# A change to a kernel

A Trainium2 kernel in raw Bass. Each change is traced through the code before it is run; then its result is given, and at the end why.

## The inputs

From the reference program:

~~~python
kernel_name = 'mk_adaln_attn_ffn_d1_seqx_r8_3fd736'
~~~

The reference program's inputs, by name, type and shape:

~~~text
x: float32 [4, 256, 256]
cond_2048: float32 [4, 256]
L0_cond_W_ih: float32 [256, 768]
L0_cond_W_hh: float32 [256, 768]
L0_cond_b_ih: float32 [768]
L0_cond_b_hh: float32 [768]
L0_attn_Wq: float32 [256, 2048]
L0_attn_bq: float32 [2048]
L0_attn_Wk: float32 [256, 2048]
L0_attn_bk: float32 [2048]
L0_attn_Wv: float32 [256, 2048]
L0_attn_bv: float32 [2048]
L0_attn_Wo: float32 [2048, 256]
L0_attn_bo: float32 [256]
L0_cond2_W_emb: float32 [256, 512]
L0_cond2_b_emb: float32 [512]
L0_cond2_g_norm: float32 [256]
L0_cond2_W_qkv: float32 [256, 768]
L0_cond2_g_q: float32 [16]
L0_cond2_g_k: float32 [16]
L0_cond2_W_out: float32 [256, 256]
L0_ffn_gate_w: float32 [16, 256]
L0_ffn_expert_gate_up: float32 [16, 352, 256]
L0_ffn_expert_down: float32 [16, 256, 176]
L0_ffn_shared_gate_up: float32 [1408, 256]
L0_ffn_shared_down: float32 [256, 704]
L0_ffn_shared_gate_vec: float32 [1, 256]
~~~

## The kernel

This version passes the check below. Parts that the changes do not touch are left out, as marked.

~~~python
from contextlib import ExitStack
import numpy as np
import concourse.bass as bass
from concourse import mybir
P = 128
F32 = mybir.dt.float32
F32R = mybir.dt.float32r
FP16 = mybir.dt.float16
ACT = mybir.ActivationFunctionType
ALU = mybir.AluOpType
AX = mybir.AxisListType
B, T, D = 4, 256, 256
J = D // P
NT = B * T
TILES = NT // P
HALF = 512
H2, DH2 = 16, 16
TC = T // P
# ... lines 19 to 22 left out
QB = T // H1
LEADING = 2 * QB
LATE = 2
class Count:
    def __init__(self, sem):
        self.sem, self.n = sem, 0
# ... lines 29 to 40 left out
def ahead(nc, stack, tag, shapes, sems, place=None):
    tensors = cut(place, shapes.values()) if place is not None else [
        stack.enter_context(nc.sbuf_tensor(f"{n}_{tag}", s, F32)) for n, s in shapes.items()]
    held = dict(zip(shapes, tensors))
    for name in sems:
        held[name] = stack.enter_context(nc.semaphore(f"{name}_{tag}"))
    return held
def gru_block(nc, dram, wq, gruT, QT, load_ahead):
    WS, HS = 32.0, 16.0
    GS = WS * HS
    with ExitStack() as ctx:
        def sb(name, shape, dt=F32):
            return ctx.enter_context(nc.sbuf_tensor(name, shape, dt))
        def sem(name):
            return ctx.enter_context(nc.semaphore(name))
# ... lines 56 to 67 left out
        bias = sb("bias_rows", [P, 4 * D], FP16)
        const = sb("const", [P, B * QB], FP16)
        condT = sb("condT", [P, J, B])
# ... lines 71 to 84 left out
        wq_one, wq_ready, g_one, g_ready = sem("wq_one"), sem("wq_ready"), sem("g_one"), sem("g_ready")
# ... lines 86 to 90 left out
        add, times = new_scan[:, 0:24], new_scan[:, 24:48]
# ... lines 92 to 348 left out
def attention_block(nc, dram, held, wq, gruT, QT, x1, load_ahead):
    scale = float(DH1) ** -0.5
    units = H1 * B
    with ExitStack() as ctx:
        def sb(name, shape, dt=F32):
            return ctx.enter_context(nc.sbuf_tensor(name, shape, dt))
        def sem(name):
            return ctx.enter_context(nc.semaphore(name))
        mask, ident, bo, wkv, wo = held["mask"], held["ident"], held["bo"], held["wkv"], held["wo"]
# ... lines 358 to 361 left out
        probs = sb("probs", [P, 2, 3 * P])
# ... lines 363 to 378 left out
        rsum = sb("rsum", [P, 2, TC])
        rinv = sb("rinv", [P, 2, TC])
# ... lines 381 to 391 left out
        qh_ready, s_psum, k_psum, v_psum, t_psum, o_psum, op_done = (sem(n) for n in (
            "qh_ready", "s_psum", "k_psum", "v_psum", "t_psum", "o_psum", "op_done"))
        k_ready, v_ready, pT_ready, oT_hi_ready, oT_ready = (sem(n) for n in (
            "k_ready", "v_ready", "pT_ready", "oT_hi_ready", "oT_ready"))
        max_ready, nmax_ready, exp_done, rinv_ready, p_ready, x1_ready = (sem(n) for n in (
            "max_ready", "nmax_ready", "exp_done", "rinv_ready", "p_ready", "x1_ready"))
# ... lines 398 to 447 left out
            def score_unit(par, b, bank):
                for tc in range(TC):
                    mm = pe.matmul(bank[:, tc * P:(2 * tc + 1) * P],
                                   qh[:, par, b, tc * P:(tc + 1) * P],
                                   kh[:, par, b, 0:(tc + 1) * P], start=True, stop=True)
                mm.then_inc(s_psum, 1)
# ... lines 454 to 533 left out
        def _(act):
# ... lines 535 to 559 left out
            def head(i, h, par, last):
                for b in range(B):
# ... lines 562 to 572 left out
                    nc.scalar.activation(oT_hi[:], OB[:, 0:T], ACT.Identity,
                                         bias=wo[:, par, D:D + 1]).then_inc(oT_hi_ready, 1)
            heads(act, head)
        @block.vector
        def _(dve):
# ... lines 578 to 591 left out
            def maxima(n, par, bank):
                dve.wait_ge(s_psum, n + 1)
                nc.vector.memset(waiter[:], 0.0)
                for tc in range(TC):
                    c = slice(tc * P, (2 * tc + 1) * P)
                    a = nc.vector.tensor_tensor_reduce(
                        out=logits[:, par, c], in0=bank[:, c], in1=mask[:, c], scale=scale,
                        scalar=-3.0e38, op0=ALU.add, op1=ALU.max, accum_out=rmax[:, par, tc:tc + 1])
                a.then_inc(max_ready, 1)
                dve.wait_ge(max_ready, n + 1)
                nc.vector.tensor_scalar(nmax[:, par, :], rmax[:, par, :], -1.0, None,
                                        ALU.mult).then_inc(nmax_ready, 1)
            def inverse(n, par):
                dve.wait_ge(exp_done, n + 1)
                nc.vector.reciprocal(rinv[:, par, :], rsum[:, par, :]).then_inc(rinv_ready, 1)
# ... lines 607 to 610 left out
            def head(i, h, par, last):
                for b in range(B):
# ... lines 613 to 616 left out
                    dve.wait_ge(t_psum, u + 1)
# ... lines 618 to 622 left out
                    nc.vector.scalar_tensor_tensor(out=oT_lo[:], in0=OB[:, 0:T],
                                                   scalar=wo[:, par, D:D + 1],
                                                   in1=oT_hi[:].bitcast(F32), op0=ALU.add,
                                                   op1=ALU.subtract).then_inc(oT_ready, 1)
# ... lines 627 to 637 left out
        def _(pool):
            def query(h, par):
                if isinstance(h, int):
                    src = QT[:, h + 2].rearrange("p b r c -> p b (r c)")
                else:
                    src = QT[:, bass.ds(h + 2, 1)].rearrange("p o b r c -> p (o b) (r c)")
                nc.gpsimd.tensor_copy(qh[:, par], src).then_inc(qh_ready, 1)
            def weights(n, par):
                pool.wait_ge(rinv_ready, n + 1)
# ... lines 647 to 652 left out
            def split(raw, hi, lo, loaded, count, written, n, done):
                pool.wait_ge(loaded, count)
                nc.gpsimd.tensor_tensor(waiter_p[:], raw[0:1, 0:1], raw[0:1, 0:1], ALU.add)
                nc.gpsimd.tensor_copy(hi, raw).then_inc(written, 1)
                pool.wait_ge(written, n)
                nc.gpsimd.tensor_tensor(lo, raw, hi.bitcast(F32), ALU.subtract).then_inc(done, 1)
# ... lines 659 to 668 left out
            def head(i, h, par, last):
                for b in range(B):
# ... lines 671 to 674 left out
                    if b == 2 and not isinstance(h, int):
                        split_key(par, 16 * i + 32, h + 2)
                    if b == 3 and not last:
                        split_out(1 - par, 16 * (i + par) + 16, h + 2)
# ... lines 679 to 706 stand in the diff
        ss = sb("ss", [P, TILES])
        rms = sb("rms", [P, TILES])
# ... lines 709 to 750 stand in the diff
        @block.tensor
        def _(pe):
# ... lines 753 to 916 stand in the diff
                                               accum_out=ss[:, i:i + 1]).then_inc(ss_ready, 1)
            dve.wait_ge(emb_act, 4)
            nc.vector.tensor_scalar(gain[:].rearrange("p j b -> p (j b)"),
                                    emb[:, 0:J, :].rearrange("p j b -> p (j b)"), 1.0, None,
                                    ALU.add).then_inc(gain_ready, 1)
            dve.wait_ge(gain_ready, 1)
            for j in range(J):
                a = nc.vector.tensor_scalar(gain[:, j, :], gain[:, j, :], gnorm[:, j:j + 1], None,
                                            ALU.mult)
            a.then_inc(gain_ready, 1)
            dve.wait_ge(rms_ready, 1)
            nc.vector.reciprocal(rstd[:], rms[:]).then_inc(rstd_ready, 1)
            dve.wait_ge(rstd_ready, 1)
# ... lines 930 to 1044 stand in the diff
def ffn_loads(sp, dram, a):
    sp.dma_start(a["gw"][:], dram["gw"]).then_inc(a["w_in"], 16)
    sp.dma_start(a["ident"][:], dram["ident"]).then_inc(a["w_in"], 16)
    sp.dma_start(a["wf"][:, 0], dram["wf"][0]).then_inc(a["wf_in0"], 16)
    sp.dma_start(a["wf"][:, 1], dram["wf"][1]).then_inc(a["wf_in1"], 16)
def ffn_block(nc, dram, held, x1, yT, out):
# ... lines 1051 to 1053 left out
    with ExitStack() as ctx:
        def sb(name, shape, dt=F32):
            return ctx.enter_context(nc.sbuf_tensor(name, shape, dt))
        def sem(name):
            return ctx.enter_context(nc.semaphore(name))
        gw, ident = held["gw"], held["ident"]
        wf = held["wf"]
# ... lines 1061 to 1066 left out
        mx = sb("mxr", [P, TILES])
# ... lines 1068 to 1089 left out
        w_in, wf_in = held["w_in"], (held["wf_in0"], held["wf_in1"])
        y_hi_ready, y_lo_ready = sem("y_hi_ready"), sem("y_lo_ready")
        lg_psum, chain, exps, cw_ready, ct_psum, ct_done, es_done = (sem(n) for n in (
# ... lines 1093 to 1100 left out
        t_psum, fin_ready, stored = (sem(n) for n in (
# ... lines 1102 to 1105 left out
        def _(sp):
# ... lines 1107 to 1111 left out
            out_rows = out.rearrange("(i p) d -> p i d", p=P)
# ... lines 1113 to 1118 left out
        def _(pe):
# ... lines 1120 to 1138 left out
            def product(dst, par, c0, hf, ready):
                n = 0
                for j in range(J):
                    cols = slice((c0 + j) * P, (c0 + j + 1) * P)
# ... lines 1143 to 1147 left out
            def summed(par, hf):
                for m in range(J):
                    cols = slice((4 + m) * P, (5 + m) * P)
# ... lines 1151 to 1282 left out
        def _(pool):
# ... lines 1284 to 1290 left out
            with pool.Fori(0, NCH // 2) as i:
                for par in range(2):
# ... lines 1293 to 1295 left out
                    nc.gpsimd.tensor_tensor(waiter[:], wf[0:1, par, 0:1], wf[0:1, par, 0:1], ALU.add)
                    for cols, written, ready in ((slice(0, 4 * P), hi_written, gu_ready),
# ... lines 1298 to 1303 left out
                        nc.gpsimd.tensor_tensor(w_lo[:, par, cols], wf[:, par, cols],
                                                w_hi[:, par, cols].bitcast(F32),
                                                ALU.subtract).then_inc(ready, 1)
def program(nc, dram, out):
    with ExitStack() as late:
        def sb(stack, name, shape):
            return stack.enter_context(nc.sbuf_tensor(name, shape, F32))
# ... lines 1311 to 1314 left out
        with ExitStack() as early:
            gruT = sb(early, "gruT", [P, J, B, LEADING + T])
            QT = sb(early, "QT", [P, 2 + H1, B, QB, H1])
# ... lines 1318 to 1321 left out
        yT = sb(late, "yT", [P, J, NT])
# ... lines 1323 to 1325 left out
def laid_out(x, cond_2048, L0_cond_W_ih, L0_cond_W_hh, L0_cond_b_ih, L0_cond_b_hh, **w):
    def rows_in(a):
        return np.ascontiguousarray(a.reshape(J, P, -1).transpose(1, 0, 2))
    def cols(a):
        return np.ascontiguousarray(a.reshape(-1, P).T)
    def heads_of(w):
        return w.reshape(J, P, H1, DH1).transpose(2, 1, 0, 3).reshape(H1, P, J * DH1)
    tri = np.where(np.tri(P, dtype=bool), 0.0, -1e30).astype(np.float32)
    d = {
# ... lines 1335 to 1348 left out
        "condT": rows_in(cond_2048.T), "ident": np.eye(P, dtype=np.float32),
    }
    def hidden(gu, shared):
        a = np.concatenate([gu.reshape(E * INTER, D), shared])
        return np.concatenate([a, np.zeros((NCH * P - HID, D), a.dtype)])
# ... lines 1354 to 1357 left out
    owner = np.minimum(np.arange(NCH * P) // INTER, E)
    owner[HID:] = -1
    rows = np.where(np.arange(P) < 64, np.arange(P) % 32, P)
    select = (owner[None, :] == rows[:, None]).astype(np.float32)
    d.update({
        "wemb": rows_in(w["L0_cond2_W_emb"]), "bemb": cols(w["L0_cond2_b_emb"]),
        "gnorm": cols(w["L0_cond2_g_norm"]), "wqkv": rows_in(w["L0_cond2_W_qkv"]),
# ... lines 1365 to 1371 stand in the diff
                              down.reshape(NCH, P, D),
                              select.reshape(P, NCH, P).transpose(1, 0, 2)], 2),
    })
    return {k: np.ascontiguousarray(a) for k, a in d.items()}
def kernel(**inputs):
    import concourse.bacc as bacc
    from concourse.bass_utils import run_bass_kernel_spmd
    arrays = laid_out(**{k: np.asarray(v) for k, v in inputs.items()})
    nc = bacc.Bacc("TRN2", target_bir_lowering=False, num_devices=1)
    dram = {n: nc.dram_tensor(f"in_{n}", a.shape, F32, kind="ExternalInput").ap()
            for n, a in arrays.items()}
    out = nc.dram_tensor("out", [NT, D], F32, kind="ExternalOutput").ap()
# ... lines 1384 to 1386 left out
~~~

## The check

Each version is built for the chip and then run in the instruction-level simulator with its race detector on. The run must end, and the outputs must be finite and agree with the reference within bounds. A version can fail by a data race, a semaphore race, a deadlock, NaN or inf, wrong values, a read of memory that it has not written, or a refusal by the build. The simulator fills memory that was never written with NaN and refuses most reads of bytes that still belong to an earlier tile.

## Change 1, to the kernel above

~~~diff
--- before.py
+++ after.py
@@ -679,28 +679,32 @@
                     if not (last and b == B - 1):
                         weights(u + 1, (b + 1) % 2)
             heads(pool, head)
-ADALN_LOADS = ("wemb", "bemb", "gnorm", "condT", "wqkv", "gqk", "wout", "ident", "parity")
+ADALN_LOADS = ("wemb", "bemb", "gnorm", "condT", "wqkv", "gqk", "wout", "ident")
 def adaln_buffers(nc, stack, place):
     return ahead(nc, stack, "adaln", {
         "wemb": [P, J, 2 * D], "bemb": [P, 4], "gnorm": [P, J], "condT": [P, J, B],
-        "wqkv": [P, J, 3 * D], "gqk": [P, 2 * D], "wout": [P, J, D], "ident": [P, P],
-        "parity": [P, 2]}, ("w_in",), place)
+        "wqkv": [P, J, 3 * D], "gqk": [P, 2 * D], "wout": [P, J, D], "ident": [P, P]},
+        ("w_in",), place)
 def adaln_loads(sp, dram, a):
     for name in ADALN_LOADS:
         sp.dma_start(a[name][:], dram[name]).then_inc(a["w_in"], 16)
 def adaln_block(nc, dram, held, x1, yT, load_ahead):
     eps, scale = 1e-6, float(DH2) ** -0.5
-    PAIRS = TILES * H2 // 2
-    RUN = 2 * TC + 1
-    LEAD, PPT = 3, H2 // 2
+    UNIT = 64.0
+    SLOT, WIDE = DH2, 4 * DH2
+    HP = H2 // 2
+    QUADS = B * H2 // 4
+    LEAD = 5
+    ROT = 5
     with ExitStack() as ctx:
         def sb(name, shape, dt=F32):
             return ctx.enter_context(nc.sbuf_tensor(name, shape, dt))
         def sem(name):
             return ctx.enter_context(nc.semaphore(name))
         wemb, bemb, gnorm, condT = held["wemb"], held["bemb"], held["gnorm"], held["condT"]
-        wqkv, gqk, wout = held["wqkv"], held["gqk"], held["wout"]
-        ident, parity = held["ident"], held["parity"]
+        wqkv, gqk, wout, ident = held["wqkv"], held["gqk"], held["wout"], held["ident"]
+        ident16 = sb("ident16", [P, P], FP16)
+        g_both = sb("g_both", [P, D])
         emb = sb("emb", [P, 4, B])
         gain = sb("gain", [P, J, B])
         epst = sb("epst", [P, 1])
@@ -709,42 +713,70 @@
         rstd = sb("rstd", [P, TILES])
         xn = sb("xn", [P, TILES, D])
         xnT = sb("xnT", [P, J, NT])
-        qk = sb("qk", [P, TILES, 2 * D])
+        qk = sb("qk", [P, 2, 2 * D])
         sq = sb("sq", [P, 2, 2 * D])
-        ss2 = sb("ss2", [P, TILES, 32])
-        rms2 = sb("rms2", [P, TILES, 32])
-        rstd2 = sb("rstd2", [P, TILES, 32])
-        v = sb("v", [P, TILES, H2 // 2, 2, 2, DH2])
-        qT_hi, qT_lo = (sb(f"qT_{part}", [P, J, NT], F32R) for part in ("hi", "lo"))
-        kT_hi, kT_lo = (sb(f"kT_{part}", [P, J, B, 2, T], F32R) for part in ("hi", "lo"))
-        mx = sb("mx", [P, 4, 2])
-        nmx = sb("nmx", [P, 4, 2])
-        rsum = sb("rsum2", [P, TILES, H2])
-        rinv = sb("rinv2", [P, TILES, H2])
-        probs = sb("probs2", [P, 4, 2, T])
-        pT = sb("pT", [P, 4, HALF])
+        ss2 = sb("ss2", [P, TILES, 2 * H2])
+        rms2 = sb("rms2", [P, TILES, 2 * H2])
+        rstd2 = sb("rstd2", [P, TILES, 2 * H2])
+        v = sb("v", [P, TILES, H2, 2 * DH2])
+        q_rows = sb("q_rows", [P, TILES, H2, WIDE], FP16)
+        k_rows = sb("k_rows", [P, TILES, H2, WIDE], FP16)
+        qT = sb("qT", [P, HP, NT], FP16)
+        kT = sb("kT", [P, HP, NT], FP16)
+        mx = sb("mx", [P, TILES, H2])
+        pT = sb("pT", [P, 2, 4, TC, T])
+        o_raw = sb("o_raw", [P, 2, T])
+        rinv = sb("rinv2", [P, 2, TC, 4])
+        o = sb("o", [P, TILES, D])
         oT = sb("oT2", [P, J, NT])
-        bk = [ctx.enter_context(nc.psum_tensor(f"cb{i}", [P, HALF], F32)) for i in range(8)]
+        bk = [ctx.enter_context(nc.psum_tensor(f"cb{i}", [P, HALF], F32)) for i in range(7)]
+        turn = ctx.enter_context(nc.psum_tensor("turn", [P, 2 * HALF], FP16))
         w_in = held["w_in"]
         emb_psum, emb_act, gain_ready = (sem(n) for n in ("emb_psum", "emb_act", "gain_ready"))
+        eps_ready, ident_ready, pads, g_ready = (sem(n) for n in (
+            "eps_ready", "ident_ready", "pads", "g_ready2"))
         ss_ready, rms_ready, rstd_ready, xn_ready = (sem(n) for n in (
             "ss_ready", "rms_ready", "rstd_ready", "xn_ready"))
-        xt_psum, xt_done, qk_psum, qk_done, v_psum, v_done = (sem(n) for n in (
-            "xt_psum", "xt_done", "qk_psum2", "qk_done", "v_psum2", "v_done"))
-        sq_ready, ss2_ready, rms2_ready, rstd2_ready, qn_dve, qn_pool, qn_part = (sem(n) for n in (
-            "sq_ready", "ss2_ready", "rms2_ready", "rstd2_ready", "qn_dve", "qn_pool", "qn_part"))
-        qn_part_pool = sem("qn_part_pool")
-        t_psum, tq_done, tk_done = sem("t_psum2"), sem("tq_done"), sem("tk_done")
-        tq_hi, tk_hi = sem("tq_hi"), sem("tk_hi")
-        sc_psum, mx_ready, nmx_ready, exp_done = (sem(n) for n in (
-            "sc_psum", "mx_ready", "nmx_ready", "exp_done2"))
-        tr_psum, pt_dve, pt_act, pv_done = (sem(n) for n in (
-            "tr_psum", "pt_dve", "pt_act", "pv_done"))
-        v_zero, rinv_ready, norm_done, ot_done, y_psum, y_done = (sem(n) for n in (
-            "v_zero", "rinv_ready2", "norm_done", "ot_done2", "y_psum", "y_done"))
+        xt_psum, xt_done, qk_psum, v_psum, v_done = (sem(n) for n in (
+            "xt_psum", "xt_done", "qk_psum2", "v_psum2", "v_done"))
+        sq_ready, ss2_ready, rms2_ready, rstd2_ready, qk_ready = (sem(n) for n in (
+            "sq_ready", "ss2_ready", "rms2_ready", "rstd2_ready", "qk_ready2"))
+        kg_ready, q_hi, k_hi, q_lo, k_lo = (sem(n) for n in ("kg_ready", "q_hi", "k_hi", "q_lo", "k_lo"))
+        qt_psum, qt_done, kt_psum, kt_done = (sem(n) for n in ("qt_psum", "qt_done", "kt_psum", "kt_done"))
+        sc_psum, mx_done, shift_hi, shift_lo = (sem(n) for n in (
+            "sc_psum", "mx_done", "shift_hi", "shift_lo"))
+        q2_psum, q2_done, ct_psum, exp_done = (sem(n) for n in (
+            "q2_psum", "q2_done", "ct_psum2", "exp_done2"))
+        pv_psum, raw_done, ot_psum, rinv_ready, norm_done = (sem(n) for n in (
+            "pv_psum", "raw_done", "ot_psum", "rinv_ready2", "norm_done"))
+        yo_psum, yo_done, y_psum, y_done = (sem(n) for n in ("yo_psum", "yo_done", "y_psum", "y_done"))
         block = ctx.enter_context(nc.Block())
         def tile_cols(i):
             return slice(i * P, (i + 1) * P)
+        def batch_cols(b):
+            return slice(b * T, (b + 1) * T)
+        def slots(rows, i):
+            return rows[:, i].rearrange("p h (s d) -> p h s d", d=DH2)
+        def heads_of(columns):
+            return columns.rearrange("p (h d) -> p h d", d=DH2)
+        score_units = [(i, q) for i in range(TILES) for q in range(H2 // 4)]
+        weight_units = [(b, hp) for b in range(B) for hp in range(HP)]
+        lead = 2 * LEAD
+        order = [("score", n) for n in range(lead)]
+        for g in range(QUADS):
+            for n in (2 * g, 2 * g + 1):
+                order.append(("weight", n))
+                if n + lead < len(score_units):
+                    order.append(("score", n + lead))
+        uses = [(kind, 2 * n + e) for kind, n in order for e in range(2)]
+        place = {use: n for n, use in enumerate(uses)}
+        def bank_of(kind, n):
+            return bk[place[kind, n] % ROT]
+        def freed(eng, kind, n):
+            at = place[kind, n] - ROT
+            if at >= 0:
+                kind, n = uses[at]
+                eng.wait_ge(mx_done if kind == "score" else exp_done, n + 1)
         @block.sync
         def _(sp):
             load_ahead(sp)
@@ -753,164 +785,233 @@
             pe.wait_ge(w_in, 16 * len(ADALN_LOADS))
             for m in range(4):
                 for j in range(J):
-                    mm = pe.matmul(bk[7][:, m * B:(m + 1) * B], wemb[:, j, m * P:(m + 1) * P],
+                    mm = pe.matmul(bk[6][:, m * B:(m + 1) * B], wemb[:, j, m * P:(m + 1) * P],
                                    condT[:, j, :], start=(j == 0), stop=(j == J - 1))
             mm.then_inc(emb_psum, 1)
             for n in range(B * J):
                 b, j = n // J, n % J
-                if n >= 4:
-                    pe.wait_ge(xt_done, n - 3)
+                if n >= 2:
+                    pe.wait_ge(xt_done, n - 1)
                 for tc in range(TC):
                     i = b * TC + tc
                     pe.wait_ge(xn_ready, i + 1)
-                    mm = pe.transpose(bk[n % 4][:, tile_cols(tc)], xn[:, i, j * P:(j + 1) * P],
+                    mm = pe.transpose(bk[n % 2][:, tile_cols(tc)], xn[:, i, j * P:(j + 1) * P],
                                       ident[:])
                 mm.then_inc(xt_psum, 1)
+            def rows_turned(rows, i, psum):
+                for hp in range(HP):
+                    mm = pe.transpose(turn[:, hp * P:(hp + 1) * P],
+                                      rows[:, i, 2 * hp:2 * hp + 2, :].rearrange("p h n -> p (h n)"),
+                                      ident16[:])
+                mm.then_inc(psum, 1)
             pe.wait_ge(emb_act, 4)
-            for step in range(TILES + RUN):
-                if step >= RUN and (step - RUN) % TC == 0:
-                    b = (step - RUN) // TC
-                    pe.wait_ge(xt_done, B * J)
-                    pe.wait_ge(qn_dve, b + 1)
-                    pe.wait_ge(qn_pool, b + 1)
-                    for n in range(2 * J):
-                        which, j = n // J, n % J
-                        if b >= 1:
-                            pe.wait_ge((tq_done, tk_done)[which], J * (b - 1) + j + 1)
-                        c0 = which * D + j * P
-                        for tc in range(TC):
-                            mm = pe.transpose(bk[n][:, tile_cols(tc)],
-                                              qk[:, b * TC + tc, c0:c0 + P], ident[:])
-                        mm.then_inc(t_psum, 1)
-                if step >= TILES:
-                    continue
-                i = step
-                pe.wait_ge(xt_done, J * (i // TC + 1))
-                if i >= 2:
-                    pe.wait_ge(qk_done, i - 1)
-                    pe.wait_ge(v_done, i - 1)
+            pe.wait_ge(ident_ready, 1)
+            for step in range(TILES + 2):
+                if step < TILES:
+                    i = step
+                    pe.wait_ge(xt_done, J * (i // TC + 1))
+                    if i >= 2:
+                        pe.wait_ge(qk_ready, i - 1)
+                    for j in range(J):
+                        mm = pe.matmul(bk[2 + i % 2][:], xnT[:, j, tile_cols(i)], wqkv[:, j, 0:2 * D],
+                                       start=(j == 0), stop=(j == J - 1))
+                    mm.then_inc(qk_psum, 1)
+                    if i >= 2:
+                        pe.wait_ge(v_done, i - 1)
+                    for j in range(J):
+                        mm = pe.matmul(bk[4 + i % 2][:, 0:D], xnT[:, j, tile_cols(i)],
+                                       wqkv[:, j, 2 * D:3 * D], start=(j == 0), stop=(j == J - 1))
+                    mm.then_inc(v_psum, 1)
+                if step >= 2:
+                    i = step - 2
+                    pe.wait_ge(pads, 3)
+                    pe.wait_ge(q_hi, i + 1)
+                    pe.wait_ge(q_lo, i + 1)
+                    if i:
+                        pe.wait_ge(kt_done, i)
+                    rows_turned(q_rows, i, qt_psum)
+                    pe.wait_ge(k_hi, i + 1)
+                    pe.wait_ge(k_lo, i + 1)
+                    pe.wait_ge(qt_done, i + 1)
+                    rows_turned(k_rows, i, kt_psum)
+            def score_unit(n):
+                i, q = score_units[n]
+                for e in range(2):
+                    freed(pe, "score", 2 * n + e)
+                for c in range(2):
+                    for e in range(2):
+                        rows = slice(64 * e, 64 * e + 64)
+                        mm = pe.matmul(bank_of("score", 2 * n + e)[:, c * T:(c + 1) * T],
+                                       qT[rows, 2 * q + c, tile_cols(i)],
+                                       kT[rows, 2 * q + c, batch_cols(i // TC)],
+                                       start=True, stop=True, tile_position=(64 * e, 0))
+                mm.then_inc(sc_psum, 1)
+            def weight_unit(n):
+                b, hp = weight_units[n]
+                for e in range(2):
+                    freed(pe, "weight", 2 * n + e)
+                for kc in range(TC):
+                    for e in range(2):
+                        rows = slice(64 * e, 64 * e + 64)
+                        mm = pe.matmul(bank_of("weight", 2 * n + e)[:, kc * T:(kc + 1) * T],
+                                       kT[rows, hp, tile_cols(b * TC + kc)],
+                                       qT[rows, hp, batch_cols(b)],
+                                       start=True, stop=True, tile_position=(64 * e, 0))
+                mm.then_inc(ct_psum, 1)
+            def values(g):
+                b, q = g // 4, g % 4
+                pe.wait_ge(exp_done, 4 * (g + 1))
+                if g >= 2:
+                    pe.wait_ge(norm_done, g - 1)
+                for kc in range(TC):
+                    for c in range(4):
+                        mm = pe.matmul(bk[5 + g % 2][32 * c:32 * c + 32, 0:T],
+                                       v[:, b * TC + kc, 4 * q + c, :], pT[:, g % 2, c, kc, :],
+                                       start=(kc == 0), stop=(kc == TC - 1),
+                                       tile_position=(0, 32 * c))
+                mm.then_inc(pv_psum, 1)
+            def out_turned(g):
+                pe.wait_ge(raw_done, g + 1)
+                for tc in range(TC):
+                    mm = pe.transpose(bk[5 + g % 2][:, T + tc * P:T + (tc + 1) * P],
+                                      o_raw[:, g % 2, tc * P:(tc + 1) * P], ident[:])
+                mm.then_inc(ot_psum, 1)
+            def queries_again(i):
+                pe.wait_ge(shift_lo, i + 1)
+                if i:
+                    pe.wait_ge(q2_done, i)
+                if i >= TC and i % TC == 0 and i // TC >= 2:
+                    pe.wait_ge(y_done, i // TC - 1)
+                rows_turned(q_rows, i, q2_psum)
+            turn32 = turn[:].bitcast(F32)
+            def batch_out(b):
+                pe.wait_ge(norm_done, 4 * (b + 1))
+                if b:
+                    pe.wait_ge(y_done, b)
+                pe.wait_ge(q2_done, min(TILES, TC * (b + 2)))
                 for j in range(J):
-                    mm = pe.matmul(bk[4 + i % 2][:], xnT[:, j, tile_cols(i)], wqkv[:, j, 0:2 * D],
-                                   start=(j == 0), stop=(j == J - 1))
-                mm.then_inc(qk_psum, 1)
-                for j in range(J):
-                    mm = pe.matmul(bk[6 + i % 2][:, 0:D], xnT[:, j, tile_cols(i)],
-                                   wqkv[:, j, 2 * D:3 * D], start=(j == 0), stop=(j == J - 1))
-                mm.then_inc(v_psum, 1)
-            pe.wait_ge(tq_done, J * B)
-            pe.wait_ge(tk_done, J * B)
-            def scores(n):
-                i, j, p = n // PPT, n // 4 % J, n % 4
-                rows = slice(32 * p, 32 * p + 32)
-                if n >= 4:
-                    pe.wait_ge(exp_done, n - 3)
-                for n, (q, k) in enumerate(((qT_hi, kT_hi), (qT_hi, kT_lo), (qT_lo, kT_hi))):
-                    mm = pe.matmul(bk[p][:], q[rows, j, tile_cols(i)],
-                                   k[rows, j, i // TC].rearrange("p e t -> p (e t)"),
-                                   start=(n == 0), stop=(n == 2), tile_position=(32 * p, 0))
-                mm.then_inc(sc_psum, 1)
-            def pv_pair(n):
-                i, g, p = n // PPT, n // 4, n % 4
-                pe.wait_ge((pt_dve, pt_act)[n % 2], n // 2 + 1)
-                if p == 0 and g >= 2:
-                    pe.wait_ge(ot_done, g - 1)
-                for k in range(2 * TC):
-                    e, sc = k // TC, k % TC
-                    mm = pe.matmul(bk[6 + g % 2][32 * p:32 * p + 32, 0:P],
-                                   v[:, (i // TC) * TC + sc, n % PPT, e].rearrange("p z d -> p (z d)"),
-                                   pT[:, n % 4, k * P:(k + 1) * P], start=(k == 0),
-                                   stop=(k == 2 * TC - 1), tile_position=(0, 32 * p))
-                mm.then_inc(pv_done, 1)
-            for n in range(LEAD):
-                scores(n)
+                    for tc in range(TC):
+                        mm = pe.transpose(turn32[:, j * T + tc * P:j * T + (tc + 1) * P],
+                                          o[:, b * TC + tc, j * P:(j + 1) * P], ident[:])
+                mm.then_inc(yo_psum, 1)
+            def batch_product(b):
+                pe.wait_ge(yo_done, b + 1)
+                for m in range(J):
+                    for j in range(J):
+                        mm = pe.matmul(turn32[:, m * T:(m + 1) * T], wout[:, j, m * P:(m + 1) * P],
+                                       oT[:, j, batch_cols(b)], start=(j == 0), stop=(j == J - 1))
+                mm.then_inc(y_psum, 1)
+            pe.wait_ge(qt_done, TILES)
+            pe.wait_ge(kt_done, TILES)
             pe.wait_ge(v_done, TILES)
-            for n in range(PAIRS):
-                if n % 2 == 0:
-                    for m in range(n + LEAD, min(n + LEAD + 2, PAIRS)):
-                        scores(m)
-                pe.wait_ge(norm_done, n + 1)
-                if n >= 2:
-                    pe.wait_ge((pt_dve, pt_act)[n % 2], n // 2)
-                for k in range(2 * TC):
-                    mm = pe.transpose(bk[4 + n % 2][:, k * P:(k + 1) * P],
-                                      probs[:, n % 4, k // TC, k % TC * P:(k % TC + 1) * P], ident[:])
-                mm.then_inc(tr_psum, 1)
-                if n >= 2:
-                    pv_pair(n - 2)
-            pv_pair(PAIRS - 2)
-            pv_pair(PAIRS - 1)
-            for n in range(4):
-                m, half = n % 2, n // 2
-                pe.wait_ge(ot_done, PAIRS // 8 * (half + 1))
-                for j in range(J):
-                    mm = pe.matmul(bk[4 + n][:], wout[:, j, m * P:(m + 1) * P],
-                                   oT[:, j, half * HALF:(half + 1) * HALF],
-                                   start=(j == 0), stop=(j == J - 1))
-                mm.then_inc(y_psum, 1)
-        def transposed(eng, n):
-            eng.wait_ge(tr_psum, n + 1)
-            if n >= 4:
-                eng.wait_ge(pv_done, n - 3)
-            if n % 2:
-                nc.scalar.activation(pT[:, n % 4, :], bk[4 + n % 2][:], ACT.Copy) \
-                    .then_inc(pt_act, 1)
-            else:
-                nc.vector.tensor_copy(pT[:, n % 4, :], bk[4 + n % 2][:]).then_inc(pt_dve, 1)
+            for n in range(lead):
+                score_unit(n)
+            for i in range(TC):
+                queries_again(i)
+            for g in range(QUADS):
+                b, q = g // 4, g % 4
+                if q == 0:
+                    pe.wait_ge(q2_done, TC * (b + 1))
+                for n in (2 * g, 2 * g + 1):
+                    weight_unit(n)
+                    if n + lead < len(score_units):
+                        score_unit(n + lead)
+                if g:
+                    values(g - 1)
+                if g >= 2:
+                    out_turned(g - 2)
+                if q >= 2 and b + 1 < B:
+                    queries_again(TC * (b + 1) + q - 2)
+                if q == 1 and b:
+                    batch_out(b - 1)
+                    batch_product(b - 1)
+            values(QUADS - 1)
+            out_turned(QUADS - 2)
+            out_turned(QUADS - 1)
+            batch_out(B - 1)
+            batch_product(B - 1)
         @block.scalar
         def _(act):
+            act.wait_ge(w_in, 16 * len(ADALN_LOADS))
+            nc.scalar.activation(ident16[:], ident[:], ACT.Copy).then_inc(ident_ready, 1)
             act.wait_ge(emb_psum, 1)
             for m in range(4):
-                nc.scalar.activation(emb[:, m, :], bk[7][:, m * B:(m + 1) * B], ACT.Identity,
+                nc.scalar.activation(emb[:, m, :], bk[6][:, m * B:(m + 1) * B], ACT.Identity,
                                      bias=bemb[:, m:m + 1]).then_inc(emb_act, 1)
-            act.wait_ge(ss_ready, TILES + 1)
+            act.wait_ge(eps_ready, 1)
+            act.wait_ge(ss_ready, TILES)
             nc.scalar.activation(rms[:], ss[:], ACT.Sqrt, bias=epst[:],
                                  scale=1.0 / D).then_inc(rms_ready, 1)
             act.wait_ge(gain_ready, 2)
             for n in range(B * J):
                 b, j = n // J, n % J
                 act.wait_ge(xt_psum, n + 1)
-                nc.scalar.activation(xnT[:, j, b * T:(b + 1) * T], bk[n % 4][:, 0:T], ACT.Identity,
+                nc.scalar.activation(xnT[:, j, batch_cols(b)], bk[n % 2][:, 0:T], ACT.Identity,
                                      bias=emb[:, J + j, b:b + 1],
                                      scale=gain[:, j, b:b + 1]).then_inc(xt_done, 1)
-            for step in range(TILES + RUN):
-                if step >= RUN and (step - RUN) % TC == 0:
-                    b = (step - RUN) // TC
-                    for j in range(J):
-                        act.wait_ge(t_psum, 2 * J * b + j + 1)
-                        nc.scalar.activation(qT_hi[:, j, b * T:(b + 1) * T], bk[j][:, 0:T],
-                                             ACT.Copy).then_inc(tq_hi, 1)
-                    for j in range(J):
-                        act.wait_ge(t_psum, 2 * J * b + J + j + 1)
-                        for e in range(2):
-                            a = nc.scalar.activation(kT_hi[:, j, b, e, :], bk[J + j][:, 0:T],
-                                                     ACT.Identity, scale=parity[:, e:e + 1])
-                        a.then_inc(tk_hi, 1)
+            def squares(i):
+                act.wait_ge(qk_psum, i + 1)
+                if i >= 2:
+                    act.wait_ge(ss2_ready, i - 1)
+                nc.scalar.activation(sq[:, i % 2, :], bk[2 + i % 2][:], ACT.Square).then_inc(sq_ready, 1)
+            squares(0)
+            for step in range(TILES + 2):
+                if 1 <= step <= TILES:
+                    i = step - 1
+                    act.wait_ge(qk_ready, i + 1)
+                    nc.scalar.activation(slots(q_rows, i)[:, :, 0::2, :],
+                                         heads_of(qk[:, i % 2, 0:D]).unsqueeze(2)
+                                         .to_broadcast([P, H2, 2, DH2]), ACT.Copy).then_inc(q_hi, 1)
                 if step < TILES:
-                    act.wait_ge(qk_psum, step + 1)
-                    nc.scalar.activation(qk[:, step, :], bk[4 + step % 2][:],
-                                         ACT.Copy).then_inc(qk_done, 1)
-                if step % TC == 0 and 0 < step <= TILES:
-                    rows = slice(step - TC, step)
-                    act.wait_ge(ss2_ready, step)
-                    nc.scalar.activation(rms2[:, rows, :], ss2[:, rows, :], ACT.Sqrt, bias=epst[:],
+                    i = step
+                    act.wait_ge(ss2_ready, i + 1)
+                    nc.scalar.activation(rms2[:, i, :], ss2[:, i, :], ACT.Sqrt, bias=epst[:],
                                          scale=1.0 / DH2).then_inc(rms2_ready, 1)
-            for n in range(PAIRS + LEAD):
-                if n >= LEAD and (n - LEAD) % 2:
-                    transposed(act, n - LEAD)
-                if n >= PAIRS:
-                    continue
-                act.wait_ge(nmx_ready, n + 1)
-                if n >= 4:
-                    act.wait_ge(tr_psum, n - 3)
-                for e in range(2):
-                    h = n % PPT * 2 + e
-                    a = nc.scalar.activation(probs[:, n % 4, e, :], bk[n % 4][:, e * T:(e + 1) * T],
-                                             ACT.Exp, bias=nmx[:, n % 4, e:e + 1], scale=scale,
-                                             accum_out=rsum[:, n // PPT, h:h + 1])
-                a.then_inc(exp_done, 1)
+                if 1 <= step <= TILES:
+                    i = step - 1
+                    act.wait_ge(kg_ready, i + 1)
+                    nc.scalar.activation(slots(k_rows, i)[:, :, 0:2, :],
+                                         heads_of(qk[:, i % 2, D:2 * D]).unsqueeze(2)
+                                         .to_broadcast([P, H2, 2, DH2]), ACT.Copy).then_inc(k_hi, 1)
+                if step >= 2:
+                    i = step - 2
+                    act.wait_ge(qt_psum, i + 1)
+                    nc.scalar.activation(qT[:, :, tile_cols(i)],
+                                         turn[:].rearrange("p (h t) -> p h t", h=HP),
+                                         ACT.Copy).then_inc(qt_done, 1)
+                if step + 1 < TILES:
+                    squares(step + 1)
+            def queries_again(i):
+                act.wait_ge(q2_psum, i + 1)
+                nc.scalar.activation(qT[:, :, tile_cols(i)],
+                                     turn[:].rearrange("p (h t) -> p h t", h=HP),
+                                     ACT.Copy).then_inc(q2_done, 1)
+            def raw(g):
+                act.wait_ge(pv_psum, g + 1)
+                if g >= 2:
+                    act.wait_ge(ot_psum, g - 1)
+                nc.scalar.activation(o_raw[:, g % 2, :], bk[5 + g % 2][:, 0:T],
+                                     ACT.Copy).then_inc(raw_done, 1)
+            for i in range(TC):
+                queries_again(i)
+            for g in range(QUADS):
+                b, q = g // 4, g % 4
+                if g >= 2:
+                    act.wait_ge(pv_psum, g - 1)
+                for n in (2 * g, 2 * g + 1):
+                    act.wait_ge(ct_psum, n + 1)
+                    for e in range(2):
+                        nc.scalar.activation(pT[:, g % 2, n % 2 * 2 + e].rearrange("p k t -> p (k t)"),
+                                             bank_of("weight", 2 * n + e)[:], ACT.Exp,
+                                             scale=scale).then_inc(exp_done, 1)
+                if g:
+                    raw(g - 1)
+                if q >= 2 and b + 1 < B:
+                    queries_again(TC * (b + 1) + q - 2)
+            raw(QUADS - 1)
         @block.vector
         def _(dve):
-            nc.vector.memset(epst[:], eps).then_inc(ss_ready, 1)
+            nc.vector.memset(epst[:], eps).then_inc(eps_ready, 1)
             for i in range(TILES):
                 nc.vector.tensor_tensor_reduce(out=xn[:, i, :], in0=x1[:, i, :], in1=x1[:, i, :],
                                                scale=1.0, scalar=0.0, op0=ALU.mult, op1=ALU.add,
@@ -930,115 +1031,102 @@
             for i in range(TILES):
                 nc.vector.tensor_scalar(xn[:, i, :], x1[:, i, :], rstd[:, i:i + 1], None,
                                         ALU.mult).then_inc(xn_ready, 1)
-            dve.wait_ge(v_zero, 1)
-            for step in range(TILES + RUN):
-                if step >= RUN and (step - RUN) % TC == 0:
-                    b = (step - RUN) // TC
-                    for j in range(J):
-                        cols = slice(b * T, (b + 1) * T)
-                        dve.wait_ge(tq_hi, J * b + j + 1)
-                        nc.vector.tensor_tensor(qT_lo[:, j, cols], bk[j][:, 0:T],
-                                                qT_hi[:, j, cols].bitcast(F32),
-                                                ALU.subtract).then_inc(tq_done, 1)
-                    for j in range(J):
-                        dve.wait_ge(tk_hi, J * b + j + 1)
-                        for e in range(2):
-                            a = nc.vector.scalar_tensor_tensor(
-                                out=kT_lo[:, j, b, e, :], in0=bk[J + j][:, 0:T],
-                                scalar=parity[:, e:e + 1], in1=kT_hi[:, j, b, e, :].bitcast(F32),
-                                op0=ALU.mult, op1=ALU.subtract)
-                        a.then_inc(tk_done, 1)
-                i = step
+            for step in range(TILES + 2):
                 if step < TILES:
+                    i = step
+                    dve.wait_ge(sq_ready, i + 1)
+                    nc.vector.tensor_reduce(ss2[:, i, :], heads_of(sq[:, i % 2]),
+                                            AX.X, ALU.add).then_inc(ss2_ready, 1)
                     dve.wait_ge(v_psum, i + 1)
-                    src = bk[6 + i % 2][:, 0:D].rearrange("p (n z d) -> p n z d", z=2, d=DH2)
-                    for e in range(2):
-                        a = nc.vector.tensor_copy(v[:, i, :, e, e, :], src[:, :, e, :])
-                    a.then_inc(v_done, 1)
-                normalised = step % TC == 0 and 0 < step <= TILES
-                if normalised:
-                    b, rows = step // TC - 1, slice(step - TC, step)
-                    dve.wait_ge(rms2_ready, b + 1)
-                    nc.vector.reciprocal(rstd2[:, rows, :], rms2[:, rows, :]) \
-                        .then_inc(rstd2_ready, 1)
-                if step < TILES:
-                    dve.wait_ge(sq_ready, i + 1)
-                    nc.vector.tensor_reduce(ss2[:, i, :],
-                                            sq[:, i % 2].rearrange("p (h d) -> p h d", d=DH2),
-                                            AX.X, ALU.add).then_inc(ss2_ready, 1)
-                if normalised:
-                    dve.wait_ge(rstd2_ready, b + 1)
-                    i = b * TC
-                    q3 = qk[:, i].rearrange("p (h d) -> p h d", d=DH2)
-                    nc.vector.tensor_tensor(q3, q3, rstd2[:, i, :].unsqueeze(2)
-                                            .to_broadcast([P, 32, DH2]),
-                                            ALU.mult).then_inc(qn_part, 1)
-                    dve.wait_ge(qn_part, b + 1)
-                    nc.vector.tensor_tensor(qk[:, i], qk[:, i], gqk[:], ALU.mult) \
-                        .then_inc(qn_dve, 1)
+                    nc.vector.tensor_copy(v[:, i, :, 0:DH2], heads_of(bk[4 + i % 2][:, 0:D])) \
+                        .then_inc(v_done, 1)
+                    dve.wait_ge(rms2_ready, i + 1)
+                    nc.vector.reciprocal(rstd2[:, i, :], rms2[:, i, :]).then_inc(rstd2_ready, 1)
+                    if i >= 2:
+                        dve.wait_ge(q_lo, i - 1)
+                        dve.wait_ge(k_lo, i - 1)
+                    dve.wait_ge(rstd2_ready, i + 1)
+                    nc.vector.tensor_tensor(heads_of(qk[:, i % 2]), heads_of(bk[2 + i % 2][:]),
+                                            rstd2[:, i, :].unsqueeze(2).to_broadcast([P, 2 * H2, DH2]),
+                                            ALU.mult).then_inc(qk_ready, 1)
+                if step >= 2:
+                    i = step - 2
+                    dve.wait_ge(kt_psum, i + 1)
+                    nc.vector.tensor_copy(kT[:, :, tile_cols(i)],
+                                          turn[:].rearrange("p (h t) -> p h t", h=HP)) \
+                        .then_inc(kt_done, 1)
             def maxima(n):
+                i, q = score_units[n]
                 dve.wait_ge(sc_psum, n + 1)
-                nc.vector.tensor_reduce(mx[:, n % 4, :], bk[n % 4][:].rearrange("p (e t) -> p e t", e=2),
-                                        AX.X, ALU.max).then_inc(mx_ready, 1)
-                dve.wait_ge(mx_ready, n + 1)
-                nc.vector.tensor_scalar(nmx[:, n % 4, :], mx[:, n % 4, :], -scale, None,
-                                        ALU.mult).then_inc(nmx_ready, 1)
-            def out_rows(g):
-                dve.wait_ge(pv_done, 4 * (g + 1))
-                nc.vector.tensor_copy(oT[:, g % J, tile_cols(g // J)],
-                                      bk[6 + g % 2][:, 0:P]).then_inc(ot_done, 1)
-            def inverse(n):
-                dve.wait_ge(exp_done, n + 1)
-                heads = slice(n % PPT * 2, n % PPT * 2 + 2)
-                nc.vector.reciprocal(rinv[:, n // PPT, heads],
-                                     rsum[:, n // PPT, heads]).then_inc(rinv_ready, 1)
-            for n in range(LEAD):
+                for e in range(2):
+                    nc.vector.tensor_reduce(mx[:, i, 4 * q + e:4 * q + e + 3:2],
+                                            bank_of("score", 2 * n + e)[:]
+                                            .rearrange("p (c t) -> p c t", c=2),
+                                            AX.X, ALU.max).then_inc(mx_done, 1)
+                if q == H2 // 4 - 1:
+                    hi, lo = q_rows[:, i, :, 3 * SLOT], q_rows[:, i, :, 3 * SLOT + 1]
+                    dve.wait_ge(mx_done, 2 * n + 2)
+                    nc.vector.tensor_scalar(hi, mx[:, i, :], -1.0 / UNIT, None,
+                                            ALU.mult).then_inc(shift_hi, 1)
+                    dve.wait_ge(shift_hi, i + 1)
+                    nc.vector.scalar_tensor_tensor(out=lo, in0=mx[:, i, :], scalar=-1.0 / UNIT, in1=hi,
+                                                   op0=ALU.mult, op1=ALU.subtract) \
+                        .then_inc(shift_lo, 1)
+            def normalise(g):
+                b, q = g // 4, g % 4
+                src = bk[5 + g % 2][:, T:2 * T].rearrange("p (t c d) -> p t c d", t=TC, c=4)
+                dve.wait_ge(ot_psum, g + 1)
+                nc.vector.reciprocal(rinv[:, g % 2], src[:, :, :, DH2]).then_inc(rinv_ready, 1)
+                dve.wait_ge(rinv_ready, g + 1)
+                nc.vector.tensor_tensor(
+                    o[:, b * TC:(b + 1) * TC, q * 4 * DH2:(q + 1) * 4 * DH2]
+                    .rearrange("p t (c d) -> p t c d", c=4), src[:, :, :, 0:DH2],
+                    rinv[:, g % 2].unsqueeze(3).to_broadcast([P, TC, 4, DH2]),
+                    ALU.mult).then_inc(norm_done, 1)
+            turn32 = turn[:].bitcast(F32)
+            def batch_out(b):
+                dve.wait_ge(yo_psum, b + 1)
+                nc.vector.tensor_copy(oT[:, :, batch_cols(b)],
+                                      turn32.rearrange("p (j t) -> p j t", j=J)).then_inc(yo_done, 1)
+                dve.wait_ge(y_psum, b + 1)
+                dve.wait_ge(yo_done, b + 1)
+                nc.vector.tensor_tensor(yT[:, :, batch_cols(b)],
+                                        turn32.rearrange("p (j t) -> p j t", j=J),
+                                        oT[:, :, batch_cols(b)], ALU.add).then_inc(y_done, 1)
+            for n in range(lead):
                 maxima(n)
-                if n:
-                    inverse(n - 1)
-            for n in range(PAIRS + 1):
-                if n % 2 == 1:
-                    transposed(dve, n - 1)
-                if n + LEAD < PAIRS:
-                    maxima(n + LEAD)
-                if n + LEAD - 1 < PAIRS:
-                    inverse(n + LEAD - 1)
-                if n % 4 == 2 and n > 4:
-                    out_rows(n // 4 - 1)
-            out_rows(PAIRS // 4 - 1)
-            for n in range(4):
-                m, half = n % 2, n // 2
-                dve.wait_ge(y_psum, n + 1)
-                nc.vector.tensor_tensor(yT[:, m, half * HALF:(half + 1) * HALF], bk[4 + n][:],
-                                        oT[:, m, half * HALF:(half + 1) * HALF],
-                                        ALU.add).then_inc(y_done, 1)
+            for g in range(QUADS):
+                b, q = g // 4, g % 4
+                if 2 * g + lead < len(score_units):
+                    maxima(2 * g + lead)
+                if g >= 2:
+                    normalise(g - 2)
+                if 2 * g + 1 + lead < len(score_units):
+                    maxima(2 * g + 1 + lead)
+                if q == 1 and b:
+                    batch_out(b - 1)
+            normalise(QUADS - 2)
+            normalise(QUADS - 1)
+            batch_out(B - 1)
         @block.gpsimd
         def _(pool):
-            nc.gpsimd.memset(v[:], 0.0).then_inc(v_zero, 1)
-            for step in range(TILES + 1):
-                i = step
-                if step < TILES:
-                    pool.wait_ge(qk_done, i + 1)
-                    if i >= 2:
-                        pool.wait_ge(ss2_ready, i - 1)
-                    nc.gpsimd.tensor_tensor(sq[:, i % 2], qk[:, i], qk[:, i],
-                                            ALU.mult).then_inc(sq_ready, 1)
-                if step % TC == 0 and step > 0:
-                    b, i = step // TC - 1, step - 1
-                    pool.wait_ge(rstd2_ready, b + 1)
-                    q3 = qk[:, i].rearrange("p (h d) -> p h d", d=DH2)
-                    nc.gpsimd.tensor_tensor(q3, q3, rstd2[:, i, :].unsqueeze(2)
-                                            .to_broadcast([P, 32, DH2]),
-                                            ALU.mult).then_inc(qn_part_pool, 1)
-                    pool.wait_ge(qn_part_pool, b + 1)
-                    nc.gpsimd.tensor_tensor(qk[:, i], qk[:, i], gqk[:], ALU.mult) \
-                        .then_inc(qn_pool, 1)
-            for n in range(PAIRS):
-                pool.wait_ge(rinv_ready, n + 1)
-                heads = slice(n % PPT * 2, n % PPT * 2 + 2)
-                nc.gpsimd.tensor_tensor(probs[:, n % 4], probs[:, n % 4],
-                                        rinv[:, n // PPT, heads].unsqueeze(2).to_broadcast([P, 2, T]),
-                                        ALU.mult).then_inc(norm_done, 1)
+            nc.gpsimd.memset(q_rows[:, :, :, 3 * SLOT:], 0.0).then_inc(pads, 1)
+            nc.gpsimd.memset(k_rows[:, :, :, 3 * SLOT:], UNIT).then_inc(pads, 1)
+            nc.gpsimd.memset(v[:, :, :, DH2:], 1.0).then_inc(pads, 1)
+            pool.wait_ge(w_in, 16 * len(ADALN_LOADS))
+            nc.gpsimd.tensor_tensor(g_both[:], gqk[:, 0:D], gqk[:, D:2 * D], ALU.mult).then_inc(g_ready, 1)
+            pool.wait_ge(g_ready, 1)
+            for i in range(TILES):
+                pool.wait_ge(qk_ready, i + 1)
+                nc.gpsimd.tensor_tensor(qk[:, i % 2, D:2 * D], qk[:, i % 2, D:2 * D], g_both[:],
+                                        ALU.mult).then_inc(kg_ready, 1)
+                pool.wait_ge(q_hi, i + 1)
+                nc.gpsimd.tensor_tensor(slots(q_rows, i)[:, :, 1, :], heads_of(qk[:, i % 2, 0:D]),
+                                        slots(q_rows, i)[:, :, 0, :], ALU.subtract).then_inc(q_lo, 1)
+                pool.wait_ge(kg_ready, i + 1)
+                pool.wait_ge(k_hi, i + 1)
+                nc.gpsimd.tensor_tensor(slots(k_rows, i)[:, :, 2, :], heads_of(qk[:, i % 2, D:2 * D]),
+                                        slots(k_rows, i)[:, :, 0, :], ALU.subtract).then_inc(k_lo, 1)
 def ffn_buffers(nc, stack):
     return ahead(nc, stack, "ffn", {"gw": [P, J, E + 1], "ident": [P, P], "wf": [P, 2, 7 * P]},
                  ("w_in", "wf_in0", "wf_in1"))
@@ -1365,7 +1453,6 @@
         "gqk": np.broadcast_to(np.concatenate([np.tile(w["L0_cond2_g_q"], H2),
                                                np.tile(w["L0_cond2_g_k"], H2)]), (P, 2 * D)),
         "wout": rows_in(w["L0_cond2_W_out"]),
-        "parity": (np.arange(P)[:, None] // DH2 % 2 == np.arange(2)).astype(np.float32),
         "gw": rows_in(np.concatenate([w["L0_ffn_gate_w"], w["L0_ffn_shared_gate_vec"]]).T),
         "wf": np.concatenate([in_chunks(hidden(gu[:, :INTER], sgu[:SHARED])),
                               in_chunks(hidden(gu[:, INTER:], sgu[SHARED:])),
~~~

### Trace

1. Hunks in order.
   - Loads: `parity` goes from `ADALN_LOADS` and `adaln_buffers`.
   - Constants: `UNIT`, `SLOT`, `WIDE`, `QUADS`=16, `LEAD`=5, `ROT`=5. New `ident16`, `g_both`.
   - Buffers: `qk` drops to two slots; new fp16 `q_rows`, `k_rows`, `qT`, `kT`; `pT`, `o_raw`, `o`; seven F32 banks `bk` plus fp16 bank `turn`; new semaphores and the `freed`/`bank_of` rotation.
   - PE: xt on banks 0-1, qk on 2-3, v on 4-5, emb on 6; then scores, weights, values, output.
   - ACT, DVE and Pool are rewritten to match. `parity` leaves `laid_out`.

2. Space. `turn` is [P, 1024] fp16, 2 KiB, so seven banks plus one make eight. Large SBUF locals in KiB: `xn` 8, `xnT` 8, `qk` 4, `sq` 4, statistics 3, `v` 16, `q_rows` and `k_rows` 32, `qT` and `kT` 32, `pT` 16, `o_raw` 2, `o` 8, `oT` 8; about 143 with the small ones. The old forms of the replaced tensors took about 96 against 111 now, so growth is about 15 KiB. With 14.5 of loads, `x1`, `yT` and the FFN buffers this is near 181 of about 208. The allocation of `place` is left out, so the exact total cannot be formed.

3. Does the slot algebra hold? q holds hi in slots `0::2`, lo in slot 1, pad in 3. k holds hi in `0:2`, lo in 2, `UNIT` in 3. The 64-long product is hi·hi + lo·hi + hi·lo + 64·(pad sum). Pads are zero for the scores; later columns 48 and 49 hold hi and lo of -mx/64, giving minus the max. `g_both` on k alone equals both gains, since only the product enters. The unmasked max over 256 keys is the row's own. The algebra agrees.

4. First phase: can it lock?
   - Step 0: ACT `squares(0)`, DVE `ss2`, ACT `rms2(0)`, DVE `qk_ready`=1.
   - Step 2: PE waits `qk_ready` 1 and `v_done` 1, issues tile 2, then needs `q_hi`/`q_lo`/`k_hi`/`k_lo` 1. ACT wrote hi in step 1 and Pool follows. The k turn needs `qt_done` 1. ACT step 2 first does `q_hi(1)` and `rms2(2)`; `ss2_ready` 3 rests on `squares(2)`, issued at the end of ACT step 1 after PE's `qk_psum` 3. So `qt_done` comes.
   - DVE step 2 passes `q_lo` 1, `k_lo` 1, then `kt_psum` 1.
   - Last: PE step 9, tile 7, waits `kt_done` 7, set in DVE step 8. The phase ends.

5. Is `qk[:, i % 2]` overwritten early? DVE for i=2 waits `q_lo` 1 and `k_lo` 1; Pool's lo writes waited `q_hi` and `k_hi`, so ACT's reads precede. Pool's in-place k multiply is followed by `pool.wait_ge(kg_ready, i + 1)`. Bank 2+i%2 is rewritten after `qk_ready` i-1, which follows ACT's squares through `sq_ready`. Closed on both sides.

6. The `turn` bank in the first phase: q turned, ACT reads, `qt_done` i+1, k turned, DVE reads, `kt_done` i before the next q. One engine at a time. Output dtype equals input fp16; transposes are unit-step with even runs, the form the Trainium skill's PSUM page says lands each element at its own address.

7. Scores. Unit n writes e=0 and e=1 to different banks, so the row tiles at 0 and 64 do not share one; the PSUM page requires software to keep different row tiles apart. Each group is one matmul with start and stop. `mx[:, i, 4q+e : 4q+e+3 : 2]` gives heads 4q+e and 4q+e+2, matching c=0,1 of pair 2q+c. For q=3, e=1: 13 and 15.

8. `freed` counts. Twenty lead uses occupy places 0-19. Weight unit 0, e=0, is place 20, bank 0; place 15 is score use 15, wait `mx_done` 16, the count after that reduce. In iteration g the eight uses are w, w, s, s, w, w, s, s; offset 6 waits offset 1 (`exp_done`), 7 waits offset 2 (`mx_done` of unit 2g+10), which DVE does before `normalise(g-2)`. Offset 4 waits the previous iteration's last score; that maximum follows `normalise(g-3)`, fed by `out_turned(g-3)` in PE iteration g-1. No cycle. Before place 0, PE waits `qt_done`, `kt_done` and `v_done` at 8, so the old readers of banks 0-5 are finished; bank 6 ended with `emb_act` 4.

9. Shift. DVE writes `hi` after `mx_done` 2n+2, and `lo` after `shift_hi`. The pad memset and PE's first turn of these columns precede through `pads` 3 and `sc_psum`. `queries_again(0)` needs unit 3's maxima and (1) unit 7's, both within the ten lead units. ACT overwrites `qT` only after `q2_psum`, behind the PE's score reads of that tile; matmuls complete in program order by the TensorE page. Weights of batch b wait `q2_done` 2(b+1). At g=6, `queries_again(4)` waits `shift_lo` 5 (unit 19); scores reach unit 23 by then.

10. Values. `pT[:, g%2, n%2*2+e]` is head 4q+2(n%2)+e, the c that `v` uses. ACT waits `pv_psum` g-1 before reusing the slot. The four column groups write separate quadrants, so each first matmul clears only its own bits. Rows 16-31 of a quadrant get the sum because `v` pads are 1.0. Bank 5+g%2 goes PE, `raw_done`, PE transpose, `ot_psum`, DVE; reuse waits `norm_done` g-1. `o_raw` reuse waits `ot_psum` g-1. All serial.

11. Does the batch output collide with query turns on `turn`? At g=5: `norm_done` 4 comes from `normalise(3)` in DVE's iteration 5, fed by `out_turned(3)` just earlier. `q2_done` min(8, 4)=4 came at g=2 and 3. The next turn, i=4 at g=6, waits `y_done` 1; i=6 at g=10 waits `y_done` 2. `batch_product` waits `yo_done`, DVE adds after `y_psum`. The last pass waits `norm_done` 16, `y_done` 3, `q2_done` 8. Drained each time.

12. Tail. In the loop DVE reaches `normalise(13)`, then 14 and 15; PE does `values(15)` needing `norm_done` 14, then `out_turned(14)` with ACT's `raw(14)` at g=15, then 15 with `raw(15)`. Counts meet.

13. Operands. Pool touches only SBUF; no DVE operation has two PSUM inputs; fp16 PSUM is only read by ACT and DVE, while TensorE writes it by transposes. `turn[:].bitcast(F32)` must yield 512 columns; the Trainium skill does not say how the builder handles that widening, and the rest fits it. `ss_ready` is now TILES with `eps_ready` separate, matching the moved memset.

14. Weighing: no fault emerged. The riskiest new access is the shared `turn` bank between query turns and batch output, closed by `pe.wait_ge(y_done, i // TC - 1)` and the `q2_done` wait in `batch_out`. The remaining doubt is a build rule on the fp16-to-F32 view or space. The forecast is a pass.

Verdict before the run: it passes the check (chance of passing: 80 in 100).

### Result

The version passed the check. It also gave the right result on a Trainium2 chip.

## Why change 1 passed

A near version deadlocked:

~~~text
DeadlockException: Deadlock detected!
simulate(): machine quiescent with 26 timeline(s) still parked — deadlock:
  core 0 I-17936: parked on SemWait { wait: SyncWait { sync_type: semaphore, id: 202, ant_name: Some("qt_done"), wait_mode: sem_ge_imm, wait_value: Some(1), wait_reg: None }, receive_overhead_ns: 29 }
  core 0 I-18911: parked on SemWait { wait: SyncWait { sync_type: semaphore, id: 188, ant_name: Some("qk_psum2"), wait_mode: sem_ge_imm, wait_value: Some(4), wait_reg: None }, receive_overhead_ns: 4 }
[cut]
~~~

From that version to this one:

~~~diff
--- before.py
+++ after.py
@@ -974,6 +974,4 @@
                                          heads_of(qk[:, i % 2, D:2 * D]).unsqueeze(2)
                                          .to_broadcast([P, H2, 2, DH2]), ACT.Copy).then_inc(k_hi, 1)
-                if step + 1 < TILES:
-                    squares(step + 1)
                 if step >= 2:
                     i = step - 2
@@ -982,4 +980,6 @@
                                          turn[:].rearrange("p (h t) -> p h t", h=HP),
                                          ACT.Copy).then_inc(qt_done, 1)
+                if step + 1 < TILES:
+                    squares(step + 1)
             def queries_again(i):
                 act.wait_ge(q2_psum, i + 1)
~~~

The easiest place to lock is the first phase, where ACT and PE wait on each other across steps. At `step` 2, PE issues tile 2's projection (`qk_psum` 3), turns `q_rows` of tile 0, then stops at `pe.wait_ge(qt_done, i + 1)` with i=0. Only ACT's copy of `turn` into `qT` raises `qt_done`. PE gives `qk_psum` 4 one step later, behind that wait.

In this version ACT's step 2 runs the `qt_done` copy before `squares(step + 1)`. It needs only `qt_psum` 1, which PE has already raised, so PE goes on to the `k_rows` turn and step 3, and `squares(3)` then finds `qk_psum` 4.

The near version put `squares(3)` ahead of the copy. Its message shows both ends: I-17936 parked on `qt_done` 1, and I-18911 parked on `qk_psum2` 4. The printed code has PE as the only waiter on the first and ACT's `squares` as the only waiter on the second, so the pair is PE and ACT, though the message names no engine. Each increment stands behind the other engine's wait in program order. This rule comes from the code and the message. The other parked timelines likely follow from this pair; the message is cut.

The trace in hindsight. Step 4 decided it: it ran the first phase with numbers, including `squares(2)` "issued at the end of ACT step 1", and concluded that `qt_done` comes. It did not say that in ACT's step 2 the copy stands before `squares(3)`, the order on which the near version failed. The last step instead ranked the shared `turn` bank as the riskiest place, which no shown run tests by breaking it. On recount, one sentence of step 8 is too wide: the eight-use pattern holds only for g up to 10, since unit 2g+10 does not exist from g=11 on and each iteration there has four weight uses; its conclusion of no cycle still stands. The result settles the doubts of steps 2 and 13: the allocation fits, and the build accepts the F32 view of `turn`. Step 2's total rested on partly left-out allocations.

To carry over. When a software-pipelined loop mixes work for a later tile with the hand-back of an earlier one, check on each in-order engine that the hand-back comes before any wait whose increment the other engine issues only after receiving it.
